# A change to a kernel

A Trainium2 kernel in Tile. Each change is traced through the code before it is run; then its result is given, and at the end why.

## The inputs

From the reference program:

~~~python
kernel_name = 'mk_conv_seq_d4_conv_nhwc128_d1afa3'
~~~

The reference program's inputs, by name, type and shape:

~~~text
x: float32 [4, 64, 64, 128]
L0_conv_qkv_w: float32 [128, 384]
L0_conv_qkv_b: float32 [384]
L0_conv_proj_w: float32 [128, 128]
L0_conv_proj_b: float32 [128]
L0_conv_rpb: float32 [4, 13, 13]
L0_conv_g1_w: float32 [128, 64]
L0_conv_g1_b: float32 [64]
L0_conv_g2_w: float32 [64, 1]
L0_conv_g2_b: float32 [1]
L1_conv_gn_scale: float32 [128]
L1_conv_gn_bias: float32 [128]
L1_conv_wq: float32 [128, 128]
L1_conv_bq: float32 [128]
L1_conv_wk: float32 [128, 128]
L1_conv_bk: float32 [128]
L1_conv_wv: float32 [128, 128]
L1_conv_bv: float32 [128]
L1_conv_wo: float32 [128, 128]
L1_conv_bo: float32 [128]
L2_conv_W_left: float32 [128, 128]
L2_conv_b_left: float32 [128]
L2_conv_W_right: float32 [128, 128]
L2_conv_b_right: float32 [128]
L2_conv_W_gate: float32 [128, 128]
L2_conv_b_gate: float32 [128]
L2_conv_W_eq: float32 [128, 128]
L2_conv_b_eq: float32 [128]
L2_conv_W_out: float32 [128, 128]
L2_conv_b_out: float32 [128]
L2_conv_ln_scale: float32 [128]
L2_conv_ln_bias: float32 [128]
L3_conv_Win: float32 [128, 512]
L3_conv_conv_w: float32 [256, 1, 3, 3]
L3_conv_conv_b: float32 [256]
L3_conv_Wxproj: float32 [256, 10]
L3_conv_dt_weight: float32 [4, 256, 8]
L3_conv_A_log: float32 [1024, 1]
L3_conv_D_param: float32 [1024]
L3_conv_dt_bias: float32 [1024]
L3_conv_gamma: float32 [256]
L3_conv_beta: float32 [256]
L3_conv_Wout: float32 [256, 128]
~~~

## The kernel

This version passes the check below. Parts that the changes do not touch are left out, as marked.

~~~python
from contextlib import ExitStack
import concourse.bass as bass
import concourse.tile as tile
from concourse import mybir
from concourse.masks import make_identity
from concourse._compat import with_exitstack
F32 = mybir.dt.float32
AF = mybir.ActivationFunctionType
ALU = mybir.AluOpType
AX = mybir.AxisListType
PSUM = bass.MemoryType.PSUM
DRAM = bass.MemoryType.DRAM
P = 128
B, H, W, C = 4, 64, 64, 128
L = H * W
NT = L // P
BR, BC = 8, 16
CH = 512
NCH = L // CH
HEADS, HD, KS = 4, 32, 7
NEG = -1.0e30
GH = 64
DI = 256
RANK = 8
NDBL = RANK + 2
MA = {}
MB = {}
COL = {}
ROW = {}
def _layout(into, parts):
    at = 0
    for name, n in parts:
        into[name] = (at, at + n)
        at += n
    return at
NMA = _layout(MA, [("qkv", 384), ("proj", 128), ("g1", GH), ("wq", 128), ("wk", 128), ("right", 128), ("gate", 128),
                   ("out", 128), ("group", 128), ("wv", 128), ("wo", 128), ("left", 128), ("eq", 128), ("cmask", 64)])
NMB = _layout(MB, [("win", 512), ("wout", 256), ("wx", 2 * NDBL)])
NCOL = _layout(COL, [("bq0", 1), ("bk0", 1), ("g1b", 1), ("g2w", 1), ("gn_s", 1), ("gn_b", 1), ("bq", 1), ("bk", 1),
                     ("b_left", 1), ("b_right", 1), ("b_gate", 1), ("b_eq", 1), ("ln_s", 1), ("ln_b", 1),
                     ("conv_b", 2), ("a_log", 8), ("d", 8), ("dt_b", 8), ("gamma", 2), ("beta", 2)])
NROW = _layout(ROW, [("bv0", 128), ("proj_b", 128), ("b_out", 128), ("g2b", 1), ("bv", 128), ("bo", 128)])
RC = CH // W
SC = 2 * CH
class Early:
    pass
def region(n, dy, dx):
    return max(0, -dy - RC * n), min(RC, H - dy - RC * n), max(0, -dx), min(W, W - dx)
@with_exitstack
def conv_seq(ctx, tc, x, mata, matb, cols, rows, rpb, dtw, convw, sel, out):
    nc = tc.nc
    xf = x.rearrange("b h w c -> b (h w) c")
    of = out.rearrange("b h w c -> b (h w) c")
    dram = ctx.enter_context(tc.tile_pool(name="dram", bufs=1, space=DRAM))
    const = ctx.enter_context(tc.tile_pool(name="const", bufs=1))
    x3_d = [dram.tile([P, L], F32, name=f"x3_d{b}") for b in range(B)]
    def stored(name):
        return [[dram.tile([P, L], F32, name=f"{name}{b}_{f}") for f in range(2)] for b in range(B)]
    ub_d, zf_d = stored("ub_d"), stored("zf_d")
    dbl_d = [dram.tile([NDBL, L], F32, name=f"dbl_d{b}") for b in range(B)]
    ct_d = [dram.tile([1, L], F32, name=f"ct_d{b}") for b in range(B)]
    gw_d, bw_d = dram.tile([P, 2, C], F32, name="gw_d"), dram.tile([P, C], F32, name="bw_d")
    y_d = [
        [
            [[dram.tile([P, SC], F32, name=f"y{t}_{b}{f}{n}") for n in range(L // SC)] for f in range(2)]
# ... lines 66 to 69 left out
    ident = const.tile([P, P], F32, name="ident")
    make_identity(nc, ident)
    col = const.tile([P, NCOL], F32, name="col")
    nc.sync.dma_start(col, cols)
    def cl(name, i=0, n=1, p=P):
        a = COL[name][0] + i
        return col[0:p, a:a + n]
    dt = const.tile([P, DI], F32, name="dt")
    nc.sync.dma_start(dt, dtw)
    na = const.tile([P, 2 * B], F32, name="na")
    nc.scalar.activation(na, cl("a_log", n=2 * B), AF.Exp)
    nc.vector.tensor_scalar(na, na, -1.0, None, ALU.mult)
    big = ctx.enter_context(tc.tile_pool(name="big", bufs=1))
    def ring(shape, name):
        return big.tile(shape, F32, name=name, tag="ring", bufs=5)
# ... lines 85 to 90 left out
):
    nc = tc.nc
    wp = ctx.enter_context(tc.tile_pool(name="wa", bufs=1))
    tmp = ctx.enter_context(tc.tile_pool(name="tmp", bufs=2))
    sml = ctx.enter_context(tc.tile_pool(name="sml", bufs=3))
    psp = ctx.enter_context(tc.tile_pool(name="psA", bufs=1, space=PSUM))
    def ps_s(shape, name):
        return psp.tile(shape, F32, name=name, tag="s", bufs=4)
    def ps_t(shape, name):
        return psp.tile(shape, F32, name=name, tag="t", bufs=2)
    def ps_o(shape, name):
        return psp.tile(shape, F32, name=name, tag="o", bufs=2)
    nma, nrow = MA["wv"][0], ROW["bv"][0]
    ma = wp.tile([P, nma], F32, name="ma")
    nc.sync.dma_start(ma, mata[:, 0:nma])
    row = wp.tile([P, nrow], F32, name="row")
# ... lines 107 to 110 left out
    def m(name, p=P):
        a, e = MA[name]
        return ma[0:p, a:e] if e <= nma else once[0:p, a - nma:e - nma]
    def rw(name, tiles=None):
        a, e = ROW[name]
        r = row[:, a:e] if e <= nrow else once[:, NMA - nma + a - nrow:NMA - nma + e - nrow]
        return r if tiles is None else r.unsqueeze(1).to_broadcast([P, tiles, r.shape[-1]])
    def load_x(b, xt=None, tiles=(0, NT)):
        if xt is None:
            xt = ring([P, NT, C], f"x_{b}")
        src = xf[b].rearrange("(r w) c -> r w c", w=W)
        for j in range(*tiles):
            r, c = BR * (j // 4), BC * (j % 4)
            nc.sync.dma_start(xt[:, j, :], src[r:r + BR, c:c + BC, :])
        return xt
    x_next = load_x(0, tiles=(0, 8))
    cols_of = (19, 22, 19)
    t_d = [dram.tile([BC, HEADS, 2 * KS - 1, n], F32, name=f"t_d{k}") for k, n in enumerate(cols_of)]
    queues = [nc.sync, nc.gpsimd]
    def dma(dst, src):
        queues.reverse()
        return queues[0].dma_start(dst, src)
    neg = tmp.tile([4 * BC, (2 * KS - 1) * 22], F32, name="neg", tag="c512", bufs=9)
# ... lines 134 to 148 left out
    win = wp.tile([P, 2 * DI], F32, name="win")
    nc.sync.dma_start(win, matb[:, MB["win"][0]:MB["win"][1]])
    wx = wp.tile([P, 2, HD], F32, name="wx")
    nc.gpsimd.memset(wx, 0.0)
    cc = wp.tile([P, 2, 9], F32, name="cc0")
# ... lines 154 to 157 left out
    kept_row = wp.tile([P, 2, W], F32, name="kept_row")
    w_le = wp.tile([P, P], F32, name="w_le")
    nc.vector.tensor_tensor(w_le, m("left"), m("eq"), ALU.add)
    b_le = wp.tile([P, 1], F32, name="b_le")
    nc.vector.tensor_tensor(b_le, cl("b_left"), cl("b_eq"), ALU.add)
    b_rs = wp.tile([P, 1], F32, name="b_rs")
    nc.vector.tensor_scalar(b_rs, cl("b_right"), float(W), None, ALU.mult)
    ng2b = wp.tile([P, 1], F32, name="ng2b")
    nc.vector.tensor_scalar(ng2b, rw("g2b"), -1.0, None, ALU.mult)
    sbq0 = wp.tile([P, 1], F32, name="sbq0")
    nc.vector.tensor_scalar(sbq0, cl("bq0"), HD ** -0.5, None, ALU.mult)
    ones = wp.tile([P, P], F32, name="ones")
    nc.vector.memset(ones, 1.0)
    wv_t = tmp.tile([P, P], F32, name="wv_t", tag="c512", bufs=9)
    wvo = wp.tile([P, P], F32, name="wvo")
    vrow = wp.tile([P, C], F32, name="vrow")
    bqk = wp.tile([P, 2], F32, name="bqk")
    spread = tmp.tile([P, 2, P], F32, name="spread", tag="c512", bufs=9)
# ... lines 176 to 193 left out
    def transpose_tiles(src, j0, dst, evac):
        pt = ps_t([P, 4, P], "pt")
        for k in range(4):
            nc.tensor.transpose(pt[:, k, :], src[:, j0 + k, :], ident)
        evac(dst, pt.rearrange("p k t -> p (k t)"))
    def reach(at, n, size):
        first = min(max(at - KS // 2, 0), size - KS)
        return first, min(max(at + n - 1 - KS // 2, 0), size - KS) + KS - first
    def edge(at, n, size):
        return 0 if at == 0 else 2 if at + n == size else 1
    def in_blocks(t, n=4):
        return t.rearrange("p (r b c) -> p r b c", b=n, c=BC)
    v_d = [dram.tile([L, C], F32, name=f"v_d{b}") for b in range(B)]
    edge_d = {}
    def fill_bias(dst, rv, cv, at):
        nk, d = cols_of[cv], dst.rearrange("p (h k) -> p h k", h=HEADS)
        src = t_d[cv].rearrange("q h d k -> q h (d k)")
        first = reach(at, BR, H)[0]
        for qr in range(BR):
            start = reach(at + qr, 1, H)[0]
            to, fr = start - first, start - (at + qr) + KS - 1
            dma(d[BC * qr:BC * qr + BC, :, to * nk:(to + KS) * nk], src[:, :, fr * nk:(fr + KS) * nk])
    def edge_bias(rv):
        t = wp.tile([P, HEADS * 11 * 60], F32, name="be", tag="be")
        if rv in edge_d:
            nc.sync.dma_start(t, edge_d[rv])
        else:
# ... lines 221 to 226 left out
            edge_d[rv] = dram.tile([P, HEADS * 11 * 60], F32, name=f"edge_d{rv}")
            nc.sync.dma_start(edge_d[rv], t)
        return t
    def bias_tiles():
        return [wp.tile([P, HEADS * 14 * n], F32, name=f"bias_m{k}", tag=f"bm{k}") for k, n in enumerate(cols_of)]
    bias_m = bias_tiles()
    bias_d = [dram.tile([P, HEADS * 14 * n], F32, name=f"bias_d{k}") for k, n in enumerate(cols_of)]
# ... lines 234 to 241 left out
    def layer_0(b, xt, edge_t):
        qT = big.tile([P, NT, P], F32, name=f"qT0_{b}", tag="qT")
        kT = big.tile([P, H, W], F32, name=f"kT0_{b}", tag="kT")
        vs = big.tile([P, 30, C], F32, name=f"v0_{b}", tag="v")
        hT = ring([P, L], f"hT_{b}")
        st = sml.tile([P, NCH, 6], F32, name="st1", tag="st1", bufs=1)
        gate = sml.tile([P, NT], F32, name="gate", tag="gate", bufs=2)
        q0, k0, v0 = (MA["qkv"][0] + C * k for k in range(3))
        def pin(ins):
            return tc.keep_in_program_order(ins)
        part_of = {}
        def take_in(n, part):
# ... lines 254 to 257 left out
            if part == 0:
# ... lines 259 to 261 left out
                x = part_of[n] = tmp.tile([P, CH], F32, name="xT", tag="xT", bufs=4)
# ... lines 263 to 276 left out
            elif part == 2:
# ... lines 278 to 281 left out
                vt = tmp.tile([P, 4, C], F32, name="vt", tag="c512", bufs=9)
                pin(nc.vector.tensor_tensor(vt, pv, rw("bv0", 4), ALU.add))
                nc.sync.dma_start(v_d[b][CH * n:CH * n + CH, :].rearrange("(k p) c -> p k c", p=P), vt)
            else:
                x = part_of.pop(n)
                pg = ps_o([GH, CH], "pg")
                pin(nc.tensor.matmul(pg, lhsT=m("g1"), rhs=x, start=True, stop=True))
                g1 = tmp.tile([GH, 4, P], F32, name="g1", tag="g1")
# ... lines 290 to 293 left out
        def gate_of(n):
            g1 = part_of.pop(n)
            pg2 = ps_o([P, 4], "pg2")
            for k in range(4):
                pin(nc.tensor.matmul(pg2[:, k:k + 1], lhsT=g1[:, k, :], rhs=cl("g2w", p=GH), start=True, stop=True))
            g = gate[:, 4 * n:4 * n + 4]
            pin(nc.scalar.activation(g, pg2, AF.Exp, bias=ng2b, scale=-1.0))
            pin(nc.vector.tensor_scalar(g, g, 1.0, None, ALU.add))
            pin(nc.vector.reciprocal(g, g))
        def hand_on(n):
            pt = ps_t([P, 4, P], "pt")
            for k in range(4):
                pin(nc.tensor.transpose(pt[:, k, :], xt[:, 4 * n + k, :], ident))
            pin(nc.scalar.copy(hT[:, bass.ts(n, CH)], pt.rearrange("p k t -> p (k t)")))
        def statistics(n):
            pin(nc.vector.bn_stats(st[:, n, :], hT[:, bass.ts(n, CH)]))
        def bias_in(i):
            gb = tmp.tile([P, C], F32, name="gb", tag="gb")
            nc.gpsimd.tensor_scalar(gb, rw("proj_b"), gate[:, i:i + 1], 1.0, ALU.mult, ALU.mult)
            nc.gpsimd.tensor_tensor(xt[:, i, :], xt[:, i, :], gb, ALU.add)
        trios, blocks, edges = {}, {}, {0: edge_t}
        def score(i):
# ... lines 316 to 338 left out
            mx = sml.tile([P, HEADS], F32, name="mx0", tag="mx0", bufs=4)
# ... lines 340 to 354 left out
        def soften(i, heads):
            k = blocks[i]
            if heads[0] == 0:
                k.sm = sml.tile([P, HEADS], F32, name="sm0", tag="sm0", bufs=4)
            for h in heads:
                pin(nc.scalar.activation(
                    k.pr[:, h], k.pr[:, h], AF.Exp, bias=k.mx[:, h:h + 1], accum_out=k.sm[:, h:h + 1]
                ))
        def normalise(i):
            k = blocks[i]
            pin(nc.vector.reciprocal(k.sm, k.sm))
            for h in range(HEADS):
                nc.gpsimd.tensor_scalar(k.pr[:, h], k.pr[:, h], k.sm[:, h:h + 1], 1.0, ALU.mult, ALU.mult)
            k.prT = []
        def by_key(i, g, evac):
            k = blocks[i]
            if g < len(k.tiles):
                at, n, _ = k.tiles[g]
                pt = ps_t([P, HEADS, P], "pt0")
                for h in range(HEADS):
                    pin(nc.tensor.transpose(pt[0:n, h, :], k.pr[:, h, at:at + n], ident))
                prT = tmp.tile([P, HEADS, P], F32, name="prT0", tag="c512", bufs=9)
                pin(evac(prT[0:n], pt[0:n]))
                k.prT.append(prT)
        def value(i):
            k = blocks[i]
            po = ps_o([P, P], "po0")
            for g, (at, n, slot) in enumerate(k.tiles):
                for h in range(HEADS):
                    hp = slice(HD * h, HD * h + HD)
                    pin(nc.tensor.matmul(
                        po[hp, :], lhsT=vs[0:n, slot, hp], rhs=k.prT[g][0:n, h, :],
                        start=(g == 0), stop=(g == len(k.tiles) - 1),
                    ))
            k.oT = tmp.tile([P, P], F32, name="oT0", tag="oT")
            pin(nc.scalar.copy(k.oT, po))
        def project(i):
            k = blocks.pop(i)
            pp = ps_o([P, C], "pp0")
            pin(nc.tensor.matmul(pp, lhsT=k.oT, rhs=m("proj"), start=True, stop=True))
            pin(nc.vector.scalar_tensor_tensor(xt[:, i, :], pp, gate[:, i:i + 1], xt[:, i, :], ALU.mult, ALU.add))
# ... lines 396 to 399 left out
        for i in range(-3, NT + 5):
# ... lines 401 to 406 left out
            if 0 <= i - 2 < NT:
                project(i - 2)
            if 0 <= i < NT:
                by_key(i, 0, nc.scalar.copy)
# ... lines 411 to 426 left out
    def layer_1(b, xt, hT, st, between):
        mv = sml.tile([P, 2], F32, name="mv1", tag="mv1", bufs=1)
# ... lines 429 to 431 left out
        gm = sml.tile([P, 1], F32, name="gm", tag="gm", bufs=1)
        nc.vector.tensor_copy(gm, pm)
        dv = sml.tile([P, 1], F32, name="dv", tag="dv", bufs=1)
        nc.vector.tensor_tensor(dv, mv[:, 0:1], gm, ALU.subtract)
        vv = sml.tile([P, 1], F32, name="vv", tag="vv", bufs=1)
# ... lines 437 to 439 left out
        sd = sml.tile([P, 1], F32, name="sd", tag="sd", bufs=1)
        nc.vector.tensor_scalar(sd, pvar, 1e-6, None, ALU.add)
        nc.scalar.activation(sd, sd, AF.Sqrt)
        ga = sml.tile([P, 1], F32, name="ga", tag="ga", bufs=1)
        nc.vector.reciprocal(ga, sd)
        nc.vector.tensor_tensor(ga, ga, cl("gn_s"), ALU.mult)
        qT = big.tile([P, L], F32, name=f"qT1_{b}", tag="qT")
        kT = big.tile([P, L], F32, name=f"kT1_{b}", tag="kT")
        v = big.tile([P, NT, C + 1], F32, name=f"v1_{b}", tag="v")
# ... lines 449 to 464 left out
        G = 4
        class Block:
            pass
        def start(i):
            k = Block()
            k.st = ring([P, NT, P], "st")
            k.mx = tmp.tile([P, G, P], F32, name="mx1", tag="mx1")
            return k
        def score(i, k, g):
            ps = ps_s([P, G, P], "sc1")
            for r in range(G):
                nc.tensor.matmul(
                    ps[:, r, :], lhsT=kT[:, bass.ts(G * g + r, P)], rhs=qT[:, bass.ts(i, P)], start=True, stop=True
                )
            nc.scalar.copy(k.st[:, G * g:G * g + G, :], ps)
            if g > 0:
                nc.vector.tensor_tensor(k.mx, k.st[:, 0:G, :] if g == 1 else k.mx, ps, ALU.max)
        def fold(k):
            mx = k.mx
            for n in (2, 1):
                nc.vector.tensor_tensor(mx[:, 0:n, :], mx[:, 0:n, :], mx[:, n:2 * n, :], ALU.max)
        def turn_maxima(k):
            pt = ps_t([P, P], "pt1")
            nc.tensor.transpose(pt, k.mx[:, 0, :], ident)
            nm = sml.tile([P, 1], F32, name="nm1", tag="nm1")
            nc.vector.tensor_reduce(nm, pt, AX.X, ALU.max, negate=True)
            k.dm = tmp.tile([P, P], F32, name="dm1", tag="dm1")
            nc.vector.tensor_scalar(k.dm, ident, nm, None, ALU.mult)
        def soften(k):
            pb = ps_t([P, P], "pb1")
            nc.tensor.matmul(pb, lhsT=ones, rhs=k.dm, start=True, stop=True)
            for h in range(2):
                part = k.st[:, 16 * h:16 * h + 16, :]
                nc.vector.tensor_tensor(part, part, pb.unsqueeze(1).to_broadcast([P, 16, P]), ALU.add)
                nc.scalar.activation(part, part, AF.Exp)
        def value(k, g):
            if g == 0:
                k.po = ps_o([P, C + 1], "po1")
            for j in range(G * g, G * g + G):
                nc.tensor.matmul(k.po, lhsT=k.st[:, j, :], rhs=v[:, j, :], start=(j == 0), stop=(j == NT - 1))
        def finish(i, k):
            ri = sml.tile([P, 1], F32, name="ri1", tag="ri1")
            nc.vector.reciprocal(ri, k.po[:, C:C + 1])
            nc.vector.scalar_tensor_tensor(xt[:, i, :], k.po[:, 0:C], ri, xt[:, i, :], ALU.mult, ALU.add)
# ... lines 509 to 526 left out
    def by_block(t, order):
        return t.rearrange("p (b r c) -> p " + order, b=4, c=BC)
    eps = wp.tile([P, 1], F32, name="eps2")
    nc.vector.memset(eps, 1e-5)
    fresh = {}
    def layer_2(b, xt):
        kept = {}
        def turn(n):
            xT = tmp.tile([P, CH], F32, name="x2T", tag="c512", bufs=9)
            transpose_tiles(xt, 4 * n, xT, nc.scalar.copy)
            rs = sml.tile([P, CH // W], F32, name="rs", tag="rs")
            nc.vector.tensor_reduce(rs, by_block(xT, "r b c"), AX.XY, ALU.add)
            kept[n] = xT, rs
        def mix(n):
# ... lines 541 to 543 left out
            rt = sml.tile([P, CH // W], F32, name="rt", tag="rt")
# ... lines 545 to 547 left out
            sg = tmp.tile([P, CH], F32, name="sg", tag="c512", bufs=9)
# ... lines 549 to 551 left out
            o1 = tmp.tile([P, CH], F32, name="o1", tag="c512", bufs=9)
# ... lines 553 to 559 left out
        def add(n):
# ... lines 561 to 566 left out
            mv = sml.tile([P, 4, 2], F32, name="mv2", tag="mv2")
            for k in range(4):
                st = sml.tile([P, 6], F32, name="st2", tag="st2")
                nc.vector.bn_stats(st, xt[:, 4 * n + k, :])
                nc.vector.bn_aggr(mv[:, k, :], st)
            rd = sml.tile([P, 4], F32, name="rd2", tag="rd2")
# ... lines 573 to 575 left out
        def norm(n):
# ... lines 577 to 581 left out
            if stays:
                x3 = fresh[n] = tmp.tile([P, CH], F32, name="x3k", tag="g1")
            else:
                x3 = tmp.tile([P, CH], F32, name="x3", tag="c512", bufs=9)
# ... lines 586 to 594 left out
    def by_image_rows(t):
        return t.rearrange("p (i j) -> p i j", j=W)
    def front(b):
        xh = wp.tile([P, 2, 2, RC + 2, W], F32, name="xh", tag="be")
        accs = [wp.tile([P, 2, CH], F32, name=f"acc{k}", tag=f"bm{2 * k}") for k in range(2)]
        u0 = wp.tile([P, 2, CH], F32, name="u0", tag="bm1")
        x_of, parts_of, sums, u_of = {}, [], {}, {}
        def at_end(i, n):
            return i == B - 1 and n >= 4
        def by_product(i, n):
            return n == 3 or at_end(i, n)
        def load(i, n):
            if at_end(i, n):
                x_of[i, n] = fresh.pop(n)
                return
            x = x_of[i, n] = tmp.tile([P, CH], F32, name="xc", tag="g1")
            nc.sync.dma_start(x, x3_d[i][:, bass.ts(n, CH)])
        def project(i, n):
            me = n & 1
            for f in range(2):
                pi = ps_s([P, CH], "pi")
                nc.tensor.matmul(pi, lhsT=win[:, P * f:P * f + P], rhs=x_of[i, n], start=True, stop=True)
                nc.scalar.copy(xh[:, me, f, 1:RC + 1, :], by_image_rows(pi))
            row = nc.vector if at_end(i, n) and n > 5 else nc.gpsimd
            if n == 4 and i < b:
                nc.gpsimd.tensor_copy(xh[:, me, :, 0, :], kept_row)
            elif n > 0:
                row.tensor_copy(xh[:, me, :, 0, :], xh[:, 1 - me, :, RC, :])
                row.tensor_copy(xh[:, 1 - me, :, RC + 1, :], xh[:, me, :, 1, :])
        def project_row(i, n):
            me = n & 1
            x = tmp.tile([P, W], F32, name="xr", tag="oT")
            nc.sync.dma_start(x, x3_d[i][:, CH * n:CH * n + W])
            pi = ps_t([P, 2, W], "pr3")
            for f in range(2):
                nc.tensor.matmul(pi[:, f, :], lhsT=win[:, P * f:P * f + P], rhs=x, start=True, stop=True)
            nc.scalar.copy(xh[:, 1 - me, :, RC + 1, :], pi)
            nc.gpsimd.tensor_copy(kept_row, xh[:, 1 - me, :, RC, :])
        def silu(i, n, to, of):
            ins = nc.scalar.activation(to, of, AF.Silu)
            if not at_end(i, n):
                tc.keep_in_program_order(ins)
        def gate(i, n):
            x = x_of.pop((i, n))
            for f in range(2):
                pz = ps_s([P, CH], "pz")
                nc.tensor.matmul(pz, lhsT=win[:, DI + P * f:DI + P * f + P], rhs=x, start=True, stop=True)
                zf = tmp.tile([P, CH], F32, name="zf", tag="c512", bufs=9)
                silu(i, n, zf, pz)
                nc.sync.dma_start(zf_d[i][f][:, bass.ts(n, CH)], zf)
        def tap(n, f, dy, dx):
            r0, r1, c0, c1 = region(n, dy, dx)
            t = 3 * (dy + 1) + dx + 1
            acc = by_image_rows(accs[n & 1][:, f, :])[:, r0:r1, c0:c1]
            return acc, xh[:, n & 1, f, 1 + r0 + dy:1 + r1 + dy, c0 + dx:c1 + dx], cc[:, f, t:t + 1]
        def begin(n, f):
            acc, x, c = tap(n, f, 0, 0)
            nc.scalar.activation(acc, x, AF.Identity, bias=cl("conv_b", f), scale=c)
        def taps(i, n):
            v = (1, 0) if n < NCH - 1 else (-1, 0)
            gp, ve = [v, (-1, 1), (1, -1), (1, 1)], [(-v[0], 0), (0, -1), (0, 1), (-1, -1)]
            return (gp[:2], ve + gp[2:]) if i == B - 1 and n in (5, 7) else (gp, ve)
        def multiply(i, n, f, which):
            for k in which:
                dy, dx = taps(i, n)[0][k]
                acc, x, c = tap(n, f, dy, dx)
                if k == 0:
                    sums[n, f] = tmp.tile([P, CH], F32, name="gsum", tag="c512", bufs=9)
                    nc.scalar.activation(by_image_rows(sums[n, f]), x, AF.Copy, scale=c)
                else:
                    p = tmp.tile([P, CH], F32, name="tp", tag="xT", bufs=4)
                    p = by_image_rows(p)[:, 0:acc.shape[1], 0:acc.shape[2]]
                    nc.scalar.activation(p, x, AF.Copy, scale=c)
                    parts_of.append((i, n, f, k, p))
        def add_parts():
            for i, n, f, k, p in parts_of:
                of = taps(i, n)[0]
                r0, r1, c0, c1 = region(n, *of[k])
                a = by_image_rows(sums[n, f])[:, r0:r1, c0:c1]
                nc.gpsimd.tensor_tensor(a, a, p, ALU.add)
                if k == len(of) - 1:
                    acc = accs[n & 1][:, f, :]
                    nc.gpsimd.tensor_tensor(acc, acc, sums.pop((n, f)), ALU.add)
            parts_of.clear()
        def add_taps(i, n, f):
            for dy, dx in taps(i, n)[1]:
                acc, x, c = tap(n, f, dy, dx)
                nc.vector.scalar_tensor_tensor(acc, x, c, acc, ALU.mult, ALU.add)
        def diagonals():
            dg = x_of["dg"] = ring([P, 2, 9, P], "dg")
            for f in range(2):
                for t in range(9):
                    nc.gpsimd.tensor_scalar(dg[:, f, t, :], ident, cc[:, f, t:t + 1], None, ALU.mult)
        def convolve_by_pe(i, n, f, part=None):
            if part != 1:
                sums[n, f] = ps_o([P, CH], "pc3")
            ps = sums[n, f]
            order = [(dy, dx) for dy in (-1, 0, 1) for dx in (-1, 0, 1) if (dy, dx) != (0, 0)]
            order = order[5:] if part == 1 else [(0, 0)] + order
            for k, (dy, dx) in enumerate(order):
                r0, r1, c0, c1 = region(n, dy, dx)
                if dy == 1 and part is not None:
                    r0, r1 = (RC - 1, RC) if part else (0, RC - 1)
                ins = nc.tensor.matmul(
                    by_image_rows(ps)[:, r0:r1, c0:c1], lhsT=x_of["dg"][:, f, 3 * (dy + 1) + dx + 1, :],
                    rhs=xh[:, n & 1, f, 1 + r0 + dy:1 + r1 + dy, c0 + dx:c1 + dx], start=(k == 0 and part != 1),
                    stop=(k == len(order) - 1 and part != 0),
                )
                if k == 0:
                    tc.keep_in_program_order(ins)
        def activate(i, n, apart=False):
            if apart:
                u_of[i, n] = [tmp.tile([P, CH], F32, name="u1", tag="c512", bufs=9) for _ in range(2)]
                for f in range(2):
                    if i == B - 1 and (n, f) in ((6, 0), (6, 1), (7, 0)):
                        nc.scalar.activation(u_of[i, n][f], sums.pop((n, f)), AF.Silu, bias=cl("conv_b", f))
                    else:
                        silu(i, n, u_of[i, n][f], accs[n & 1][:, f, :])
            else:
                u_of[i, n] = [u0[:, f, :] for f in range(2)]
                silu(i, n, u0, accs[n & 1])
        def sum_of(i, n, f, b):
            at = L - CH * (n + 1) if i & 1 else CH * n
            return y_d[(i ^ b) >> 1][b][f][at // SC][:, at % SC:at % SC + CH]
        def copy_du(i, n):
            m = (L - CH * (n + 2)) // SC
            for f in range(2):
                for b2 in range(B):
                    if b2 != i - 1:
                        nc.sync.dma_start(y_d[(i ^ b2) >> 1][b2][f][m], y_d[(i ^ (i - 1)) >> 1][i - 1][f][m])
        def lower(i, n):
            lo, hi = CH * n, CH * n + CH
            u = u_of[i, n]
            pd = ps_t([P, P], "pd")
            for f in range(2):
                for g in range(4):
                    nc.tensor.matmul(
                        pd[HD * g:HD * g + HD, :], lhsT=wx[:, f, :], rhs=u[f][:, bass.ts(g, P)],
                        start=(f == 0), stop=(f == 1),
                    )
            dq = tmp.tile([P, P], F32, name="dq", tag="gb")
            nc.scalar.copy(dq, pd)
            for g in range(4):
                nc.sync.dma_start(dbl_d[i][:, lo + P * g:lo + P * g + P], dq[HD * g:HD * g + NDBL, :])
            if by_product(i, n):
                pb = ps_s([P, CH], "pb3")
                for g in range(4):
                    r = HD * g + RANK
                    nc.tensor.matmul(
                        pb[:, bass.ts(g, P)], lhsT=ident[:, r:r + 1].to_broadcast([P, P]), rhs=dq, start=True, stop=True
                    )
            else:
                bb = x_of[i, n, "b"] = tmp.tile([P, CH], F32, name="bb0", tag="c512", bufs=9)
                nc.sync.dma_start(bb, dbl_d[i][RANK:RANK + 1, lo:hi][0].partition_broadcast(P))
            for f in range(2):
                du = tmp.tile([P, CH], F32, name="du", tag="c512", bufs=9)
                nc.scalar.activation(du[:, ::-1] if i & 1 else du, u[f], AF.Copy, scale=cl("d", 2 * i + f))
                if i & 1:
                    nc.gpsimd.dma_start(sum_of(i, n, f, i - 1), du, accum_op=ALU.add)
                else:
                    nc.sync.dma_start(sum_of(i, n, f, i), du)
            if by_product(i, n):
                times_b(i, n, pb, nc.vector)
        def times_b(i, n, bb, engine):
            for f, u in enumerate(u_of.pop((i, n))):
                engine.tensor_tensor(u, u, bb, ALU.mult)
                nc.sync.dma_start(ub_d[i][f][:, bass.ts(n, CH)], u)
        def turn_c(i, part):
            if part == 0:
                ct = x_of["c"] = tmp.tile([W, 2, W], F32, name="ct", tag="gb")
                nc.sync.dma_start(ct[:, 0, :], by_image_rows(dbl_d[i][RANK + 1:RANK + 2, :])[0])
            else:
                ct = x_of.pop("c")
                pt = ps_t([W, W], "pt3")
                nc.tensor.transpose(pt, ct[:, 0, :], ident[0:W, 0:W])
                nc.scalar.copy(ct[:, 1, :], pt)
                nc.sync.dma_start(by_image_rows(ct_d[i])[0], ct[:, 1, :])
        def output_weights():
            a = MB["wout"][0]
            wo, gw, bb, bw = (tmp.tile([P, 2, C], F32, name=k, tag="c512", bufs=9) for k in ("wo3", "gw0", "bb3", "bw0"))
            nc.sync.dma_start(wo, matb[:, a:a + 2 * C].rearrange("p (f c) -> p f c", f=2))
            pb = ps_t([P, C], "pw3")
            for f in range(2):
                nc.vector.tensor_scalar(gw[:, f, :], wo[:, f, :], cl("gamma", f), None, ALU.mult)
                nc.vector.tensor_copy(bb[:, f, :], cl("beta", f).to_broadcast([P, P]))
                nc.tensor.matmul(pb, lhsT=bb[:, f, :], rhs=wo[:, f, :], start=(f == 0), stop=(f == 1))
            nc.vector.tensor_copy(bw[:, 0, :], pb)
            nc.vector.memset(bb[:, 0, :], 1.0 / DI)
            pg = ps_t([P, C], "pw3")
            for f in range(2):
                nc.tensor.matmul(pg, lhsT=bb[:, 0, :], rhs=gw[:, f, :], start=(f == 0), stop=(f == 1))
            for f in range(2):
                nc.vector.tensor_tensor(gw[:, f, :], gw[:, f, :], pg, ALU.subtract)
            nc.sync.dma_start(gw_d, gw)
            nc.sync.dma_start(bw_d, bw[:, 0, :])
        whole = [(b - 1, 4 + j) for j in range(4)] if b > 0 else [None] * 4
        whole += [(b, j) for j in range(4)]
        takes = [[(b - 1, 4), (b - 1, 5)], [(b - 1, 6)], [(b - 1, 7)]] if b > 0 else [[], [], []]
        takes += [[(b, j)] for j in range(4)] + [[(b, 4)] if b == B - 1 else []]
        u_at = [4 * k + 7 for k in range(6)] + [30, 32 + (b == B - 1)]
        def convolve(i, n, fs, half):
            for f in fs:
                if half == 0:
                    begin(n, f)
                multiply(i, n, f, range(len(taps(i, n)[0]))[2 * half:2 * half + 2])
            for f in fs if half else []:
                add_taps(i, n, f)
        def end(i):
            c = B - 1
            if i in (30, 34, 38):
                n = i // 4 - 2
                load(c, n)
                project(c, n)
            if i == 31:
                gate(c, 5)
            if i in (30, 31):
                convolve(c, 4, range(2), i - 30)
            if i == 34:
                convolve(c, 5, range(2), 0)
                convolve(c, 5, range(2), 1)
                activate(c, 4, True)
            if i in (35, 36):
                convolve_by_pe(c, 6, i - 35, 0)
            if i == 36:
                lower(c, 4)
                activate(c, 5, True)
            if i == 37:
                lower(c, 5)
                gate(c, 6)
            if i == 38:
                convolve(c, 7, (1,), 0)
                convolve(c, 7, (1,), 1)
                for f in range(2):
                    convolve_by_pe(c, 6, f, 1)
                activate(c, 6, True)
                convolve_by_pe(c, 7, 0)
                lower(c, 6)
                gate(c, 7)
            if i == 39:
                activate(c, 7, True)
            if i == 40:
                lower(c, 7)
                for n in (2, 4, 6):
                    copy_du(c, n)
            if i == NT:
                early.ub = big.tile([P, L], F32, name="ub_0", tag="qT")
                early.dbl, early.cb = ring([P, L], "dbl"), ring([P, L], "cb_0")
                for k in range(2):
                    nc.sync.dma_start(early.dbl[32 * k:32 * k + NDBL, :], dbl_d[k])
                for g in range(2):
                    nc.sync.dma_start(early.ub[:, bass.ts(g, L // 2)], ub_d[0][0][:, bass.ts(g, L // 2)])
                nc.sync.dma_start(early.cb, dbl_d[0][RANK + 1:RANK + 2, :][0].partition_broadcast(P))
        def turn(i):
            j, r = divmod(i, 4)
            add_parts()
            if i == -1:
                for c in takes[0]:
                    load(*c)
                return
            now = whole[j] if j < 8 else None
            if j < 8:
                if r == 0:
                    for c in takes[j]:
                        project(*c)
                    if j == 7 and b < B - 1:
                        project_row(b, 4)
                if now and j < 7:
                    convolve(*now, (r // 2,), r & 1)
                elif now and r < 2:
                    convolve(*now, range(2), r)
                if r == 3:
                    for c in takes[j]:
                        gate(*c)
                    for c in takes[j + 1] if j < 7 else []:
                        load(*c)
            for k, at in ((0, 16), (2, 28), (4, 32)):
                if i == at and whole[k] and whole[k][0] & 1:
                    copy_du(*whole[k])
            if b > 0 and i == 8 and (b - 1) & 1:
                copy_du(b - 1, 2)
            for c, at in zip(whole, u_at):
                if c and i == at:
                    activate(*c, at >= 32)
                if c and i == at + 1:
                    lower(*c)
                if c and i == at + 2 and not by_product(*c):
                    times_b(*c, x_of.pop((*c, "b")), nc.gpsimd)
            if b > 0 and i in (22, 24):
                turn_c(b - 1, (i - 22) // 2)
            if b == 0 and i == 3:
                output_weights()
            if b == B - 1 and i == 6:
                diagonals()
            if b == B - 1:
                end(i)
        return turn
    for t, d in zip(bias_m, bias_d):
        nc.sync.dma_start(d, t)
    coming = layer_0(0, x_next, edge_of[0])
    ahead = [x_next]
    for b in range(B):
        xt = ahead.pop(0)
        for _ in coming:
            pass
        parts = layer_2(b, xt)
        def between(i):
            n, part = divmod(i - 6, 4)
            if i == 6 and b + 1 < B:
                ahead.append(load_x(b + 1))
            if i >= 6 and n < NCH:
                parts[part](n)
            first_part(i)
            if b + 1 < B and i == NT + 1:
                edge_of[b + 1] = edge_bias(0)
            if b + 1 < B and i == NT + 3:
                bias_m[:] = bias_tiles()
                for t, d in zip(bias_m, bias_d):
                    nc.sync.dma_start(t, d)
        first_part = front(b)
        first_part(-1)
        layer_1(b, xt, *handed.pop(b), between)
        if b + 1 < B:
            coming = layer_0(b + 1, ahead[0], edge_of[b + 1])
        for i in range(NT + 2, NT + 6 if b + 1 < B else NT + 11):
            between(i)
            if b + 1 < B:
                next(coming)
                next(coming)
@with_exitstack
def layer_3(ctx, tc, of, dt, na, ident, cl, big, early, x3_d, ub_d, zf_d, y_d, dbl_d, ct_d, gw_d, bw_d):
    nc = tc.nc
    def pool(name, bufs=1, **kw):
        return tc.tile_pool(name=name, bufs=bufs, reuse_waits="tile", **kw)
    wp = ctx.enter_context(pool("wb"))
    gw = wp.tile([P, 2, C], F32, name="gw")
    bw = wp.tile([P, C], F32, name="bw")
    eps = wp.tile([P, 1], F32, name="eps")
    ct = wp.tile([W, 2, W], F32, name="ct")
    def place(name, tag, bufs=1):
        return big.tile([P, L], F32, name=name, tag=tag, bufs=bufs)
    dbl, ub_s, cb_s = early.dbl, [early.ub, wp.tile([P, L], F32, name="ub_1")], [early.cb, place("cb_1", "v")]
    ys = [place("y0", "kT")] + [place(f"y{b}", "ring", 5) for b in range(1, B)]
    nc.vector.memset(eps, 1e-5)
    bc_d = [[dbl_d[b][RANK:RANK + 1, :], dbl_d[b][RANK + 1:RANK + 2, :], ct_d[b]] for b in range(B)]
    def by_rows(t):
        return t.rearrange("p (i j) -> p i j", j=W)
    def turn_c(b, pt):
        nc.tensor.transpose(pt, ct[:, 0, :], ident[0:W, 0:W])
        nc.scalar.copy(ct[:, 1, :], pt)
        nc.sync.dma_start(by_rows(bc_d[b][2])[0], ct[:, 1, :])
    def load_ub(f, k):
        for g in range(2):
            half = bass.ts(g, L // 2)
            nc.sync.dma_start(ub_s[f][:, half], ub_d[k][f][:, half])
    def load_c(k, t):
        nc.sync.dma_start(cb_s[t], bc_d[k][1 + t][0].partition_broadcast(P))
    def turned(t):
        return t.rearrange("p (i j) -> p j i", j=W)
    def at(t, order, lo, hi):
        t = t[:, ::-1] if order & 1 else t
        t = turned(t) if order & 2 else t.rearrange("p (i j) -> p i j", j=W)
        return t[:, lo // W:hi // W, :]
    for b in range(2, B):
        nc.sync.dma_start(dbl[32 * b:32 * b + NDBL, :], dbl_d[b])
    NSC = L // SC
    with pool("s", 2) as sp, pool("psC", 2, space=PSUM) as psp:
        todo = []
        for k in range(B):
            one, two = k & 1, 1 - (k & 1)
            for part, f in enumerate((one, two, two, one)):
                loads = []
                if part == 0:
                    loads = [(load_ub, two, k), (load_c, k, 1)]
                elif part == 2 and k + 1 < B:
                    loads = [(load_c, k + 1, 0)]
                elif part == 3 and k + 1 < B:
                    loads = [(load_ub, two, k + 1)]
                for at_n in range(NSC):
                    n = NSC - 1 - at_n if k & 1 else at_n
                    todo.append((loads, [(f, k, 2 * (part >> 1) + q, n) for q in range(2)]))
                    loads = []
        def act(ins):
            return tc.keep_in_program_order(ins)
        def deltas(pair):
            pdt = [psp.tile([P, 2, CH], F32, name=f"pdt{j}", tag=f"dt{j}", bufs=1) for j in range(2)]
            for g in range(2):
                for j, (f, k, b, n) in enumerate(pair):
                    o, g0 = 32 * b, SC * n + CH * g
                    nc.tensor.matmul(
                        pdt[j][:, g, :], lhsT=dt[o:o + RANK, P * f:P * f + P],
                        rhs=at(dbl[o:o + RANK, :], k & 2, g0, g0 + CH), start=True, stop=True,
                    )
            parts = []
            for j, (f, k, b, n) in enumerate(pair):
                de = sp.tile([P, SC], F32, name="de", tag="de", bufs=4)
                act(nc.scalar.activation(
                    de, pdt[j].rearrange("p g t -> p (g t)"), AF.Softplus, bias=cl("dt_b", 2 * k + f)
                ))
                inp = sp.tile([P, SC], F32, name="inp", tag="inp", bufs=4)
                nc.gpsimd.tensor_tensor(
                    by_rows(inp), by_rows(de), at(ub_s[f], b ^ (k & 1), SC * n, SC * n + SC), ALU.mult
                )
                parts.append((de, inp))
            return parts
        def states():
            return psp.tile([P, SC], F32, name="h", tag="h")
        def decay(step, de, h=None):
            f, k = step[0:2]
            h = states() if h is None else h
            act(nc.scalar.activation(h, de, AF.Exp, scale=na[:, 2 * k + f:2 * k + f + 1]))
            return h
        ends, late = {}, []
        def back(f, k, b, n, inp, h):
            order = b ^ (k & 1)
            lo, hi = SC * n, SC * (n + 1)
            first, last = (NSC - 1, 0) if k & 1 else (0, NSC - 1)
            way = slice(None, None, -1) if k & 1 else slice(None)
            prev = 0.0 if n == first else ends[b]
            nc.vector.tensor_tensor_scan(h[:, way], h[:, way], inp[:, way], prev, ALU.mult, ALU.add)
            if n != last:
                ends[b] = sp.tile([P, 1], F32, name="end", tag="end", bufs=4)
                nc.vector.tensor_copy(ends[b], h[:, 0:1] if k & 1 else h[:, SC - 1:SC])
            cb = cb_s[b >> 1]
            c = (cb[:, ::-1] if order & 1 else cb)[:, lo:hi]
            flip = slice(None, None, -1) if b & 1 else slice(None)
            m = NSC - 1 - n if b & 1 else n
            there, here = y_d[k >> 1][b][f][m], ys[b][:, SC * m:SC * m + SC]
            if f == 1 and k == 2:
                nc.vector.tensor_tensor(here[:, flip], h, c, ALU.mult)
                late.append((here, there))
            else:
                yo = sp.tile([P, SC], F32, name="yo", tag="yo", bufs=6)
                nc.vector.tensor_tensor(yo[:, flip], h, c, ALU.mult)
                nc.gpsimd.dma_start(here if f == 1 and k == 3 else there, yo, accum_op=ALU.add)
        hs = [states() for _ in range(2)]
        parts = deltas(todo[0][1])
        hs = [decay(step, de, h) for step, (de, _), h in zip(todo[0][1], parts, hs)]
        for j, ((loads, pair), after) in enumerate(zip(todo, todo[1:] + [None])):
            for load, *args in loads:
                load(*args)
            coming = deltas(after[1]) if after else None
            if j > 0:
                hs = [decay(step, de) for step, (de, _) in zip(pair, parts)]
            if late and todo[j][1][0][0:2] != (1, 2):
                nc.gpsimd.dma_start(*late.pop(0), accum_op=ALU.add)
            for step, (_, inp), h in zip(pair, parts, hs):
                back(*step, inp, h)
            if j == 0:
                nc.sync.dma_start(gw, gw_d)
                nc.sync.dma_start(bw, bw_d)
                nc.sync.dma_start(ct[:, 0, :], by_rows(bc_d[B - 1][1])[0])
            if j == 18:
                turn_c(B - 1, psp.tile([P, 2, CH], F32, name="pt3", tag="dt0", bufs=1)[0:W, 0, 0:W])
            parts = coming
        assert not late
    with pool("o", 2) as op, pool("psD", 2, space=PSUM) as psp:
        def pin(ins):
            return tc.keep_in_program_order(ins)
        yts = [cb_s[0], ub_s[0], cb_s[1], ub_s[1]]
        gm = op.tile([P, 2, C + 1], F32, name="gm3", tag="gm3", bufs=1)
        nc.gpsimd.memset(gm[:, :, C:C + 1], 1.0 / DI)
        nc.gpsimd.tensor_copy(gm[:, :, 0:C], gw)
        chunks = [(b, n) for b in range(B) for n in range(NCH)]
        held = {}
        class Chunk:
            pass
        def load_turned(b):
            for m in range(NSC):
                pin(nc.sync.dma_start(yts[b][:, bass.ts(m, SC)], y_d[1][b][0][m]))
        def load(j):
            b, n = chunks[j]
            c = held[j] = Chunk()
            c.yl = op.tile([P, 2, CH], F32, name="yl", tag="yl", bufs=4)
            c.zc = op.tile([P, 2, CH], F32, name="zc", tag="zc", bufs=4)
            lo = L - CH * (n + 1) if b & 1 else CH * n
            for f in range(2):
                pin(nc.sync.dma_start(c.yl[:, f, :], y_d[0][b][f][lo // SC][:, lo % SC:lo % SC + CH]))
                pin(nc.sync.dma_start(c.zc[:, f, :], zf_d[b][f][:, bass.ts(n, CH)]))
        def add_turned(j):
            b, n = chunks[j]
            c = held[j]
            c.yc = op.tile([P, 2, CH], F32, name="yc", tag="yc", bufs=3)
            c.sum = None
            for f, yt in enumerate((yts[b], ys[b])):
                yn = c.yl[:, f, ::-1] if b & 1 else c.yl[:, f, :]
                yr = at(yt, 2 | b & 1, CH * n, CH * n + CH)
                if f == 0 and j % 4 == 2:
                    back_t = op.tile([P, CH], F32, name="back", tag="back", bufs=1)
                    pin(nc.scalar.copy(by_rows(back_t), yr))
                    c.sum = yn, back_t
                else:
                    nc.gpsimd.tensor_tensor(by_rows(c.yc[:, f, :]), by_rows(yn), yr, ALU.add)
        def times_gate(j):
            c = held[j]
            if c.sum is None:
                pin(nc.vector.tensor_tensor(c.yc, c.yc, c.zc, ALU.mult))
            else:
                ps = psp.tile([P, CH], F32, name="ysum", tag="s", bufs=1)
                for i, part in enumerate(c.sum):
                    pin(nc.tensor.matmul(ps, lhsT=ident, rhs=part, start=(i == 0), stop=(i == 1)))
                pin(nc.vector.tensor_tensor(c.yc[:, 0, :], ps, c.zc[:, 0, :], ALU.mult))
                pin(nc.vector.tensor_tensor(c.yc[:, 1, :], c.yc[:, 1, :], c.zc[:, 1, :], ALU.mult))
        def project(j, p):
            c = held[j]
            if p == 0:
                c.po = []
                c.var = op.tile([P, 4, 2], F32, name="var3", tag="var3", bufs=3)
            py = psp.tile([P, 2, DI], F32, name="py", tag="y", bufs=3)
            po = psp.tile([P, 2, C + 1], F32, name="po3", tag="o", bufs=4)
            for q in range(2):
                ts = bass.ts(2 * p + q, P)
                for f in range(2):
                    pin(nc.tensor.transpose(py[:, q, P * f:P * f + P], c.yc[:, f, ts], ident))
            for q in range(2):
                ts = bass.ts(2 * p + q, P)
                for f in range(2):
                    pin(nc.tensor.matmul(po[:, q, :], lhsT=c.yc[:, f, ts], rhs=gm[:, f, :], start=(f == 0), stop=(f == 1)))
            st = op.tile([P, 6], F32, name="st3", tag="st3", bufs=3)
            pin(nc.vector.bn_stats(st, py[:, 0, :]))
            pin(nc.vector.bn_aggr(c.var[:, 2 * p, :], st))
            nm = op.tile([P, 1], F32, name="nm3", tag="nm3", bufs=3)
            pin(nc.scalar.activation(nm, po[:, 1, C:C + 1], AF.Copy, scale=-1.0 / 16))
            sq = op.tile([P, DI], F32, name="sq3", tag="sq3", bufs=2)
            pin(nc.scalar.activation(
                sq, py[:, 1, :], AF.Square, bias=nm, scale=1.0 / 16, accum_out=c.var[:, 2 * p + 1, 1:2]
            ))
            c.po.append(po)
        def root(j):
            c = held[j]
            c.rd = op.tile([P, 4], F32, name="rd3", tag="rd3", bufs=3)
            pin(nc.scalar.activation(c.rd, c.var[:, :, 1], AF.Sqrt, bias=eps))
        def give_out(j, p):
            b, n = chunks[j]
            c = held[j]
            if p == 0:
                pin(nc.vector.reciprocal(c.rd, c.rd))
                c.ot = op.tile([P, 4, C], F32, name="ot", tag="ot", bufs=3)
# ... lines 1132 to 1142 left out
        for j in range(-2, last + 1):
            for i in range(3) if j == -2 else (j + 4,):
                if i < last:
                    load(i)
            if j in (0, 4):
                load_turned(2 if j == 0 else 3)
            if 0 <= j < last:
                project(j, 0)
            if 0 < j:
                give_out(j - 1, 0)
# ... lines 1153 to 1156 left out
            if 0 <= j < last:
                project(j, 1)
                root(j)
            if 0 < j:
# ... lines 1161 to 1163 left out
    def put(n, parts, where):
        a = np.zeros((P, n), np.float32)
        for name, value in parts.items():
            value = value.reshape(value.shape[0], -1)
            a[0:value.shape[0], where[name][0]:where[name][1]] = value
        return a
    def halves(a):
        return a.reshape(-1, P).T
# ... lines 1172 to 1212 left out
def kernel(**inputs):
# ... lines 1214 to 1218 left out
    args = {
        k: nc.dram_tensor(f"in_{k}", a.shape, mybir.dt.from_np(a.dtype), kind="ExternalInput").ap()
        for k, a in arrays.items()
    }
    out = nc.dram_tensor("out", (B, H, W, C), F32, kind="ExternalOutput").ap()
# ... lines 1224 to 1228 left out
~~~

## The check

Each version is built for the chip and then run in the instruction-level simulator with its race detector on. The run must end, and the outputs must be finite and agree with the reference within bounds. A version can fail by a data race, a semaphore race, a deadlock, NaN or inf, wrong values, a read of memory that it has not written, or a refusal by the build. The simulator fills memory that was never written with NaN and refuses most reads of bytes that still belong to an earlier tile. Tile gives a tile its slot at its first write; tiles of one tag take their slots in the order in which the code first writes them, while other ready work may be reordered; a deadlock over slots is found when the kernel is built. The race detector takes semaphore waits and drains, with what follows from them, as order. Queue order serves between TensorE's matmuls and transposes, except in the row-tile case below; on another engine it does not order a compute instruction's write after an earlier compute instruction's read, whatever the distance. It also counts as data races, when nothing orders them, two engines on one PSUM bank and 32-partition quadrant, reads included; two matmuls from different row tiles of one tiling mode into one bank and quadrant; and two Pool instructions in which different Q7 cores both read or both write the same 16 partitions, the cores being counted from each operand's start partition. A wait on an engine's compute instruction covers its earlier compute instructions. Most reads of SBUF or PSUM bytes last written under another tensor's name are refused, padding included.

## Change 1, to the kernel above

~~~diff
--- before.py
+++ after.py
@@ -846,15 +846,20 @@
                 nc.sync.dma_start(early.cb, dbl_d[0][RANK + 1:RANK + 2, :][0].partition_broadcast(P))
         def turn(i):
             j, r = divmod(i, 4)
-            add_parts()
+            if i >= 0:
+                add_parts()
+            if i == -2:
+                for c in takes[0]:
+                    load(*c)
+                return
             if i == -1:
                 for c in takes[0]:
-                    load(*c)
+                    project(*c)
                 return
             now = whole[j] if j < 8 else None
             if j < 8:
                 if r == 0:
-                    for c in takes[j]:
+                    for c in takes[j] if j > 0 else []:
                         project(*c)
                     if j == 7 and b < B - 1:
                         project_row(b, 4)
@@ -896,6 +901,9 @@
         xt = ahead.pop(0)
         for _ in coming:
             pass
+        first_part = front(b)
+        first_part(-2)
+        first_part(-1)
         parts = layer_2(b, xt)
         def between(i):
             n, part = divmod(i - 6, 4)
@@ -910,8 +918,6 @@
                 bias_m[:] = bias_tiles()
                 for t, d in zip(bias_m, bias_d):
                     nc.sync.dma_start(t, d)
-        first_part = front(b)
-        first_part(-1)
         layer_1(b, xt, *handed.pop(b), between)
         if b + 1 < B:
             coming = layer_0(b + 1, ahead[0], edge_of[b + 1])
~~~

### Trace

1. Hunks in order.
- Hunk 1: `add_parts()` is skipped for negative `i`; the loads of `takes[0]` (tag "g1", pool `tmp`, 2 slots) move to `i == -2`; `project` of `takes[0]` (writes `xh`, tag "be"; PSUM tag "s") moves to `i == -1`; it is dropped at `j == 0, r == 0`.
- Hunk 2: `front(b)`, `first_part(-2)`, `first_part(-1)` are called before `layer_2(b, xt)`.
- Hunk 3: the old `front(b)` and `first_part(-1)` before `layer_1` are removed.

2. Does skipping `add_parts()` lose a sum? `front(b)` has just made `parts_of = []`, and only `multiply` appends to it. `load` and `project` do not call it, so the list is empty at -2 and -1.

3. Does moving `front(b)` ahead of `layer_2(b, xt)` reorder instructions? The printed body of `layer_2` sets `kept = {}` and defines functions; its tail is left out. It hands back `parts`, which are called from `between` at `i >= 6`. `between` reads `first_part` as a closure variable, bound before any call. The real move is `project(takes[0])` from `first_part(0)`, inside `layer_1`, to before `layer_1` starts.

4. `takes[0]` by trip. b = 0: `[]`, nothing of it is emitted at -2, -1 or `j == 0`. `at_end(i, n)` needs `i == 3`, so all of these are DMA loads from `x3_d[b-1]`, columns 2048:2560 and 2560:3072. Who writes them? `norm` of image b-1 (partly left out): n = 4 runs at `between(25)`, n = 5 at `between(29)`, both in the previous trip. The loads keep their place relative to that trip: after the `coming` loop is drained.

5. Tag "g1" slots. Two `xc` tiles take both slots, from the loads until `gate(*c)` at i = 3 pops them. Layer 0's `g1` tiles are all written before, since `for _ in coming: pass` precedes the loads. At i = 3 `gate` comes before `load(*c)` of `takes[1]`, so the third tile waits only on readers earlier in the program. `gate` for `j == 0` is still called with `takes[0]`, and `x_of[i, n]` is only read by `project`, not popped.

6. Tag "be", one slot in `wp`, shared by `xh` and the `edge_bias` tiles. The first write of `xh` for b > 0 is `nc.scalar.copy(xh[:, me, f, 1:RC + 1, :], ...)`, now before `layer_1`. It needs the last edge tile of layer 0 for image b released. Its readers sit in `score` of layer 0 (left out), which is fully emitted by the drained generator, before `first_part(-1)`. Does `layer_1` read a "be" tile? Its printed lines use qT, kT, v, ring and small tags. The `tile()` call for `xh` already preceded `layer_1`. The next "be" tile is `edge_bias(0)` at i = 33, after. The previous `xh` has its last readers at j = 7 (i = 28, 29) of the earlier trip. No wait points forward in the program.

7. Contents of `xh`, b = 1. `project(0,4)`: me = 0, rows 1..8 of both f; `n == 4 and i < b` gives `xh[:, 0, :, 0, :]` from `kept_row`, written by `project_row(0, 4)` at i = 28 of trip 0. `project(0,5)`: me = 1, rows 1..8; row 0 from `xh[:, 0, :, 8, :]`; `xh[:, 0, :, 9, :]` from row 1 of me = 1. `convolve(0,4,(0,),0)` at i = 0 reads me = 0 rows 0..9, all written at -1 under this `xh`. `takes[1]` is projected at i = 4 with `j > 0`, onto me = 0; chunk 4's taps end at i = 3, earlier, and Tile records that write-after-read.

8. PSUM tag "s", 4 slots of one bank: four `pi` tiles of [128, 512] fp32, 2 KiB each, single matmuls with `start=True`. Each is released by its own scalar copy, which depends on the "be" slot of step 6 and on its matmul. Later `ps_s` tiles of `layer_1` (head left out) wait on those copies, which precede them. Each `pi` has one writer and one reader on the same tile, so Tile orders the pair.

9. Engine neighbours. The moved instructions are not pinned with `keep_in_program_order`. On GpSimd the copies from `kept_row` and between halves of `xh` all start at partition 0, so each core keeps its own 16 partitions; the chain copies read bytes ScalarE wrote, tracked as tile dependencies. No explicit wait is removed. No pool, shape or tag is added, so space does not grow.

10. Weighing. No certain fault was found. The riskiest access is the earlier first write of `xh` into the single "be" slot; it is closed by `for _ in coming: pass` standing before `first_part(-1)`. The remainder is the unseen head of `layer_1` and tail of `layer_2`, where a slot cycle would be the likeliest trouble. The forecast is a pass.

Verdict before the run: it passes the check (chance of passing: 90 in 100).

### Result

The version passed the check. It also gave the right result on a Trainium2 chip.

## Why change 1 passed

A near version deadlocked:

~~~text
DeadlockException: Deadlock detected!
Tile v1_1_9833 (needed by I-9834, InstMemset from kernel.py::449) is waiting for a slot of tag 'v' of pool 'big' (bufs=1); all of that tag's slots are held by v0_1_7239.
Tile xh_7355 (needed by I-9804, InstTensorCopy from kernel.py::620) is waiting for a slot of tag 'be' of pool 'wa' (bufs=1); all of that tag's slots are held by be_7758.
Tile g1_7511 (needed by I-7512, InstActivation from kernel.py::290) is waiting for a slot of tag 'g1' (without tag= or offset=, a tile's tag is its name) of pool 'tmp' (bufs=2); all of that tag's slots are held by xc_7359, xc_7361.
[cut]
~~~

From that version to this one:

~~~diff
--- before.py
+++ after.py
@@ -900,8 +900,8 @@
     for b in range(B):
         xt = ahead.pop(0)
+        for _ in coming:
+            pass
         first_part = front(b)
         first_part(-2)
-        for _ in coming:
-            pass
         first_part(-1)
         parts = layer_2(b, xt)
~~~

The fragile place is tag "g1" of pool `tmp` (bufs=2), shared by layer 0's `g1` tiles and the `xc` tiles of `load`. For b > 0 `takes[0]` holds two chunks, so the two `xc` tiles take both slots until `gate(*c)` pops them at i = 3, inside `layer_1`.

The rule comes from the code and the message: once the loads fill the tag, no layer-0 tile may still need a slot of it. Draining `coming` before `first_part(-2)` keeps this. The original kernel also drained before its loads.

The near version issued `first_part(-2)` before the drain. The message shows xc_7359 and xc_7361 holding both slots, while g1_7511, written in `take_in`, waits. xh_7355 waits for "be", held by be_7758, and v1_1_9833 waits for "v", held by v0_1_7239; both holders belong to layer 0. The message is cut, so the closing link is likely this: layer 0 cannot finish without its `g1` tile, so be_7758 is not released. `project` then cannot write `xh`, and `gate`, the last reader of `xc`, never runs. A deadlock found while building gives no program.

With the drain first, the earlier `project` waits, for its slots, only on layer-0 work that can finish.

The trace in hindsight. The forecast was right. Step 5 decided it: layer 0's `g1` tiles are all written before the loads because the drain precedes them, which is the order the near version broke. Steps 1 to 9 hold as far as the printed lines show; the reason given in step 10 is not enough on its own. Step 10 named the "be" slot as the riskiest access and placed the drain before `first_part(-1)`. The near version had that order too and still deadlocked; the order that matters is the drain before `first_part(-2)`. Steps 3, 4, 6 and 8 rested on left-out lines (`layer_2`, `norm`, `score`, the head of `layer_1`). The pass settles the doubt about a slot cycle there.

To carry over. When a prefetch is moved earlier, count the slots of its tag that it fills and find its last reader. Where it fills the tag, check that every tile of that tag from an unfinished earlier stage is written before the prefetch, if that last reader depends on the stage finishing.
